# A change to a kernel

A Trainium2 kernel in Tile. Each change is traced through the code before it is run; then its result is given, and at the end why.

## The inputs

From the reference program:

~~~python
kernel_name = 'mk_adj_resnorm_d1_adj_64_67bb22'
def setup_inputs(seed: int = 0):
    np.random.seed(seed)
    _w = jnp.asarray
    def _rec_inputs():
        import jax
        import jax.numpy as jnp
        _gk = jax.random.key(seed)
        x = -0.000929 + 1 * jax.random.normal(jax.random.fold_in(_gk, 1), (8, 2048, 64), jnp.float32)
        _w = (1.0 + jnp.arange(2048, dtype=jnp.float32)) ** -0.5
        _w = _w / _w.mean()
        _pij = jnp.clip(0.00390625 * _w[:, None] * _w[None, :], 0.0, 1.0)
        _a = jax.random.uniform(jax.random.fold_in(_gk, 2), (2048, 2048)) < _pij
        adj = _a.astype(jnp.int32)
        return x, adj
    x, adj = _rec_inputs()
    def _L0_gnn_setup():
        import jax, jax.numpy as jnp
        import numpy as np
        NEG = -1e+16
        LN_EPS = 1e-05
        def _gat_layer(h, mask, b):
            scores = jnp.einsum('...nd,...md->...nm', h, h)
            scores = jnp.where(mask, scores, NEG)
            attn = jax.nn.softmax(scores, axis=-1)
            return jnp.einsum('...nm,...md->...nd', attn, h) + b
        key = jax.random.key(seed)
        ks = jax.random.split(key, 6)
        B, N, C, H, D = (8, 2048, 64, 4, 64)
        x = jax.random.normal(ks[0], (B, N, C), dtype=jnp.float32)
        graph = jax.random.randint(ks[1], (N, N), 0, 2, dtype=jnp.int32)
        bnd_h = float(np.sqrt(6.0 / (C + D)))
        Wh = jax.random.uniform(ks[2], (H, D, C), jnp.float32, -bnd_h, bnd_h)
        bh = jnp.zeros((H, D), jnp.float32)
        bnd_o = float(np.sqrt(6.0 / (H * D + D)))
        Wo = jax.random.uniform(ks[3], (D, H * D), jnp.float32, -bnd_o, bnd_o)
        bo = jnp.zeros((D,), jnp.float32)
        gamma = jnp.ones((D,), jnp.float32)
        beta = jnp.zeros((D,), jnp.float32)
        return {'x': x, 'graph': graph, 'Wh': Wh, 'bh': bh, 'Wo': Wo, 'bo': bo, 'gamma': gamma, 'beta': beta}
    _L0_gnn_all = _L0_gnn_setup()
    _L0_gnn_in = {k: v for k, v in _L0_gnn_all.items() if k in ('Wh', 'bh', 'Wo', 'bo', 'gamma', 'beta', )}
    del _L0_gnn_all
    return {
        "x": x,
        "adj": adj,
        "L0_gnn_Wh": _L0_gnn_in["Wh"],
        "L0_gnn_bh": _L0_gnn_in["bh"],
        "L0_gnn_Wo": _L0_gnn_in["Wo"],
        "L0_gnn_bo": _L0_gnn_in["bo"],
        "L0_gnn_gamma": _L0_gnn_in["gamma"],
        "L0_gnn_beta": _L0_gnn_in["beta"],
    }
~~~

## The kernel

This version passes the check below. Parts that the changes do not touch are left out, as marked.

~~~python
from contextlib import ExitStack
import math
import ml_dtypes
import concourse.bass_types as bass_types
import numpy as np
import concourse.bass as bass
import concourse.tile as tile
from concourse import mybir
from concourse.masks import make_identity
from concourse._compat import with_exitstack
F32 = mybir.dt.float32
I32 = mybir.dt.int32
# ... lines 13 to 15 left out
AF = mybir.ActivationFunctionType
OP = mybir.AluOpType
AX = mybir.AxisListType
NEG = -1e16
EPS = 1e-5
SLOPE = 0.2
# ... lines 22 to 30 stand in the diff
LOG_TOP = 83.0
LOG_LOW = -63.0
@with_exitstack
def general_kernel(ctx: ExitStack, tc: tile.TileContext, x, adj, Wh, bh, Wo, bo, gamma, beta, out):
    nc = tc.nc
    B, N, C = x.shape
    H, D, _ = Wh.shape
    P = 128
    NB = N // P
    GI = 2
    GR = GI * P
    NG = NB // GI
    HP = H // 2
    HALF = N // 2
    const = ctx.enter_context(tc.tile_pool(name="const", bufs=1))
    big = ctx.enter_context(tc.tile_pool(name="big", bufs=1))
# ... lines 47 to 49 left out
    psum = ctx.enter_context(tc.tile_pool(name="psum", bufs=2, space=bass.MemoryType.PSUM))
    def slot(dtype, name):
        return epool.tile([P, N], dtype, tag="e", name=name)
# ... lines 53 to 71 left out
    xT = {}
# ... lines 73 to 77 left out
    def transpose_x(bp, st):
        xT[bp] = big.tile([P, N], F32, tag="xT", name=f"xT{bp}", bufs=2)
# ... lines 80 to 117 left out
    class Unit:
# ... lines 119 to 146 left out
        def scores(self, g, step):
            n = self.n
            i, half = divmod(step, 2)
# ... lines 150 to 172 left out
        def values(self, g, between):
# ... lines 174 to 188 left out
            for m in range(NB):
# ... lines 190 to 193 left out
                ahead = turned(m + 1) if m + 1 < NB else None
# ... lines 195 to 201 left out
            lo, hi = slice(0, D), slice(D, 2 * D)
# ... lines 203 to 229 left out
        def finish(self, g, z):
# ... lines 231 to 238 left out
            def norm(src, tag):
                st = small.tile([P, 4, K], F32, tag="st", name=f"st{n}_{g}_{tag}", bufs=2)
                sq = work.tile([P, K, D], F32, tag="rz", name=f"sq{n}_{g}_{tag}")
                nc.vector.tensor_reduce(st[:, 0, :], src, AX.X, OP.add)
                nc.vector.tensor_scalar(st[:, 0, :], st[:, 0, :], 1.0 / D, None, OP.mult)
                nc.vector.tensor_tensor(y, src, st[:, 0, :].unsqueeze(2).to_broadcast([P, K, D]), OP.subtract)
                nc.vector.tensor_mul(sq, y, y)
                nc.vector.tensor_reduce(st[:, 1, :], sq, AX.X, OP.add)
                nc.vector.tensor_scalar(st[:, 2, :], st[:, 1, :], 1.0 / D, EPS, OP.mult, OP.add)
                nc.gpsimd.tensor_tensor(st[:, 3, :], st[:, 2, :], mhalf, OP.pow)
                nc.vector.tensor_mul(y, y, st[:, 3, :].unsqueeze(2).to_broadcast([P, K, D]))
# ... lines 250 to 269 left out
    for k, (u, g) in enumerate(todo):
# ... lines 271 to 282 left out
        if u.second and u.bp + 1 < B // 2:
# ... lines 284 to 287 left out
        def between(s):
            nonlocal rest
            if started:
                v.scores(gv, s)
            if s == 1 and rest is not None:
                rest()
# ... lines 294 to 304 stand in the diff
    B, N, C = x.shape
    H, D, _ = Wh.shape
    P = 128
    NB = N // P
    Q = B // 2
    HP = H // 2
    K1 = D + 1
    PW = 2 * K1
    ROW = Q * PW
    PO = 2 * (D + 1)
    NS = (N - HUB) // SET
    NG = NS // 2
    M = SET * H
    GM = 2 * Q * SET
    SEG, KEEP = 8, 32
    S10 = P // SET
    FIRST = 8 * S10
    NR = (NS + FIRST - 1) // FIRST
    HALFN = N // 2
# ... lines 324 to 351 stand in the diff
        for p in range(P):
            h, s = p // 32 % 2, FIRST * r + p // 64 * 32 + p % 32
            own_bits[r, p] = position[h::2]
            for k in range(SET if s < NS else 0):
                m = int(member(k, np.int64(s), NS))
                if m % 2 == h:
                    own_bits[r, p, m // 2] += N << k
    w = SEG // 2
    own_bits = own_bits.reshape(NR, P, N // 2 // w, w).transpose(0, 1, 3, 2).reshape(NR, P, N // 2)
    powers_of = np.zeros((SET, S10, 4, 4, S10), np.float32)
    for k in range(SET):
        for i in range(S10):
# ... lines 364 to 370 stand in the diff
    def quad(m):
        return 4 * m, 4
    const = ctx.enter_context(tc.tile_pool(name="const", bufs=1))
    dram = ctx.enter_context(tc.tile_pool(name="scratch", bufs=1, space=bass.MemoryType.DRAM))
    stage = ExitStack()
    early = stage.enter_context(tc.tile_pool(name="early", bufs=1))
# ... lines 377 to 380 left out
    psum = begin.enter_context(tc.tile_pool(name="psum", bufs=2, space=bass.MemoryType.PSUM))
    def two(name, tag="s", **kw):
        return psum.tile([P, 2, 512], F32, tag=tag, name=name, **kw)
    def half(k):
        return slice(k * 64, (k + 1) * 64)
    def rows_tile(name):
        return rowp.tile([P, Q, PW], F32, tag="rows", name=name)
    def sums(p):
        return slice(p * K1, (p + 1) * K1)
    nc.scalar.preload_act_table_set("natural_log_exp_and_others")
    ident = const.tile([P, P], F32, name="ident")
    make_identity(nc, ident)
    identb = const.tile([P, P], BF16, name="identb")
    nc.vector.tensor_copy(identb, ident)
    share = [const.tile([P, n], F32, name=f"share{k}") for k, n in enumerate([HALFN, HALFN, HALFN, 512, 512, HALFN])]
    wnat = share[3][:, :H * C].rearrange("p (h c) -> p h c", h=H)
    whT = early.tile([P, H * D], F32, name="whT")
    gram = early.tile([P, H, P], F32, name="gram")
    wos = share[3][:D, H * C:H * C + H * D]
    woT = early.tile([P, HP, D], F32, name="woT")
    bhp = early.tile([P, HP], F32, name="bhp")
# ... lines 402 to 408 stand in the diff
    rall2 = const.tile([P, NV + 1, 8], F32, name="rall2")
    xT = early.tile([P, Q, N], F32, name="xT")
    own = const.tile([P, Q, NS * SET], F32, name="own")
    ownh = const.tile([P, 2, 2 * HUB], F32, name="ownh")
    keysi = const.tile([P, NS], I32, name="keysi")
    index = const.tile([P, NS], I32, name="index")
    mask = const.tile([P, NS, M], U8, name="mask")
    maskh = const.tile([P, NB, HUB * H], U8, name="maskh")
    maskt = const.tile([P, NHB, HUB], U8, name="maskt")
    es = [early.tile([P, 16 * M], F32, name=f"e{k}") for k in range(2)]
    rowts = [early.tile([P, PW], F32, name=f"rowt{k}") for k in range(4)]
    over = const.tile([P, 12], F32, name="over")
    shifts = const.tile([P, 4], F32, name="shifts")
# ... lines 422 to 428 stand in the diff
        nc.vector.memset(t[:, :, 0:PW:PW - 1], 1.0)
    def load_x(i):
        t = xrow[i]
# ... lines 432 to 444 stand in the diff
    for r in range(2):
        nc.sync.dma_start(out=wnat[half(r)], in_=Wh.rearrange("h d c -> d h c"))
    load_x(0)
    for k in range(2):
        nc.sync.dma_start(out=hubraw[k], in_=adj[0:HUB, k * NCH:(k + 1) * NCH])
# ... lines 450 to 458 left out
    powers = early.tile([P, P], BF16, name="powers")
    lift_by = early.tile([P, 32], BF16, name="lift_by")
    lift_to = early.tile([P, 512], BF16, name="lift_to")
    def make_powers():
        nc.gpsimd.dma_start(out=powers, in_=powers_in.ap())
# ... lines 464 to 494 left out
    def project(ot, cat, n):
        for hp in range(HP):
            for s in range(2):
                for j in range(2):
                    h = 2 * hp + j
                    nc.tensor.matmul(cat[half(j), s, hp * n:(hp + 1) * n], whT[half(s), h * D:(h + 1) * D],
                                     ot[half(s), h, :], start=True, stop=True)
    spare = own.bitcast(BF16).rearrange("p q n -> p (q n)")
    hubm = spare[:HUB, :N]
    hubs = spare[:HUB, N:N + NS * SET]
    raws = [own.bitcast(I32).rearrange("p q n -> p (q n)")[:, k * N:(k + 1) * N] for k in (1, 2)]
    raws.append(early.tile([P, N], I32, name="raw"))
    HW = HUB * H
    HV = HW // 4
    def hub_links():
        for k in range(2):
            nc.vector.tensor_scalar(hubm[:, k * NCH:(k + 1) * NCH], hubraw[k], 1.0, 0.0, OP.min, OP.max)
        nc.vector.tensor_tensor(hubm[:, :HUB], hubm[:, :HUB], identb[:HUB, :HUB], OP.max)
    def hub_mask():
        pm = two("pm")
        for m in range(NB):
            nc.tensor.matmul(pm[:, m // 8, (m % 8) * HUB:(m % 8 + 1) * HUB], hubm[:, m * P:(m + 1) * P],
                             identb[:HUB, :HUB], start=True, stop=True)
        for k in range(2):
            dst = maskh[:, k * 8:(k + 1) * 8, :].rearrange("p m (n h) -> p (m n) h", h=H)
            src = pm[:, k, :8 * HUB].unsqueeze(2).to_broadcast([P, 8 * HUB, H])
            if k == 0:
                nc.vector.tensor_scalar(dst, src, 0.0, 255.0, OP.is_equal, OP.mult)
            else:
# ... lines 524 to 535 stand in the diff
            s0, ns = hub_sets(b)
            nc.tensor.matmul(pm[:ns * SET, b // 8, b % 8 * HUB:(b % 8 + 1) * HUB],
                             hubs[:, s0 * SET:(s0 + ns) * SET], identb[:HUB, :HUB], start=True, stop=True)
        for b0, n in ((0, 8), (8, NHB - 9), (NHB - 1, 1)):
            np_ = hub_sets(b0)[1] * SET
            nc.vector.tensor_scalar(maskt[:np_, b0:b0 + n, :].rearrange("p b n -> p (b n)"),
                                    pm[:np_, b0 // 8, b0 % 8 * HUB:(b0 % 8 + n) * HUB], 0.0, 255.0, OP.is_equal, OP.mult)
    yh = share[5].rearrange("p (t n) -> p t n", t=2)
    def hub_columns():
        py = two("pyh")
        for t in range(2):
            for h in range(H):
                nc.tensor.matmul(py[:, t, h * 2 * HUB:(h + 1) * 2 * HUB], gram[:, h, :],
                                 xT[:, 2 * t:2 * t + 2, :HUB], start=True, stop=True)
            nc.vector.tensor_copy(yh[:, t, :].rearrange("p (n h) -> p n h", h=H),
                                  py[:, t, :H * 2 * HUB].rearrange("p (h n) -> p n h", h=H))
    def turn_x(i):
        tp = two(f"px{i}")
        turn(tp[:, 0, :], xrow[i])
        nc.scalar.copy(xT[:, :, i * P:(i + 1) * P], tp[:, 0, :].rearrange("c (q n) -> c q n", q=Q))
    def hub_scores(i, t):
        sp = two(f"sh{i}_{t}")
# ... lines 558 to 587 left out
    def hub_later(t, new):
# ... lines 589 to 603 left out
        def to_table():
            z = held.pop(("zh", t))
            ph = new(f"hh{t}", "S")
            for p in range(2):
                for hp in range(HP):
                    v = z[:, hp, p, :].rearrange("d (v k m) -> d k v m", v=2, k=2)
                    nc.tensor.matmul(ph[half(p), 0, :n], woT[:, hp, :], v, start=(hp == 0), stop=(hp == HP - 1))
# ... lines 611 to 613 left out
            nc.vector.tensor_tensor(r[:n, 1:1 + P], ph[:n, 1, :P], bob[:n].rearrange("n p d -> n (p d)"), OP.add)
            dst = table2[:HUB, :].rearrange("n (q c) -> q n c", q=Q)
            for k in range(2):
                nc.sync.dma_start(out=dst[2 * t + k], in_=r[k * HUB:(k + 1) * HUB])
        return [turn_back, through_heads, to_table]
    hub_osb = {}
    keys = share[:2]
    cand = share[4][:, :SEG * KEEP]
    best = share[4][:, SEG * KEEP:SEG * KEEP + P]
    ahead = {}
    def load_adj(b):
        nc.gpsimd.indirect_dma_start(out=raws[b % len(raws)], out_offset=None, in_=adj,
                                     in_offset=bass.IndirectOffsetOnAxis(ap=rows_at[:, b:b + 1], axis=0))
    def bits_of(b):
        a = ahead[b] = early.tile([P, 2, HALFN], BF16, tag="a", name=f"a{b}", bufs=5)
        nc.gpsimd.tensor_scalar(a, raws[b % len(raws)].rearrange("p (c h) -> p h c", h=2), 1.0, 0.0, OP.min, OP.max)
    def make_keys(r, t3, new):
        blocks = range(8 * r + 4 * t3, min(8 * r + 4 * t3 + 4, NHB))
        pk = new(f"pk{r}_{t3}")
        for b in range(2):
            for h in range(2):
                c = (2 * t3 + h) * 32
                nc.tensor.matmul(pk[c:c + 32, b, :], lift_by, lift_to, start=True, stop=False, tile_position=(0, c))
            for i, t in enumerate(blocks):
                for h in range(2):
                    c = (2 * t3 + h) * 32
                    nc.tensor.matmul(pk[c:c + 32, b, :], powers[:, i * 32:(i + 1) * 32], ahead[t][:, h, b * 512:(b + 1) * 512],
                                     start=False, stop=(t == blocks[-1]), tile_position=(0, c))
        part = slice(2 * t3 * 32, (2 * t3 + 2) * 32)
        w = SEG // 2
        kv = keys[r].bitcast(I32)[part].rearrange("p (j q) -> p j q", j=w)
        nc.vector.scalar_tensor_tensor(kv, pk[part].rearrange("p b c -> p (b c)").bitcast(I32).rearrange("p (q j) -> p j q", j=w),
                                       11, kv, OP.logical_shift_left, OP.bitwise_or)
    def pick(r):
        kv = keys[r].rearrange("p (j q) -> p j q", j=SEG // 2)
        ns = SEG // 2
        todo = []
        def top(src, dst, last):
            def job():
                nc.vector.max(out=dst, in_=src)
                if not last:
                    nc.vector.match_replace(out=src, in_to_replace=dst, in_values=src, imm_value=-1.0)
            return job
        def rest_of():
            nc.vector.tensor_reduce(over[:, 2 * r + 1:2 * r + 2], cand, AX.X, OP.max)
        for j in range(ns):
            for i in range(KEEP // 8):
                k = j * KEEP + i * 8
                todo.append(top(kv[:, j, :], cand[:, k:k + 8], i == KEEP // 8 - 1))
        def merge():
            nc.vector.tensor_reduce(over[:, 2 * r:2 * r + 1], cand.rearrange("p (j k) -> p j k", k=KEEP)[:, :ns, KEEP - 1], AX.X, OP.max)
# ... lines 665 to 670 left out
        s0 = FIRST * r
        n_r = in_round[r]
        runs = [(64 * k, s0 + 32 * k, min(32, n_r - 32 * k)) for k in range((n_r + 31) // 32)]
# ... lines 674 to 678 left out
            t = work.tile([P, 8, SET], I32, tag="member", name=f"spare{r}").rearrange("p s k -> p (s k)")
# ... lines 680 to 685 left out
        def members(a, b):
            def job():
                w = b - a
                t = work.tile([P, 8, SET], I32, tag="member", name=f"member{a}")
                nc.vector.tensor_tensor(t[:, :w], keysi[:, a:b].unsqueeze(2).to_broadcast([P, w, SET]),
                                        bits.unsqueeze(1).to_broadcast([P, w, SET]), OP.bitwise_and)
                nc.vector.tensor_scalar(mask[:, a:b, :].rearrange("p s (k h) -> p (s k) h", h=H),
                                        t[:, :w].rearrange("p s k -> p (s k)").unsqueeze(2).to_broadcast([P, w * SET, H]),
                                        0.0, 255.0, OP.is_equal, OP.mult)
            return job
        for a in range(s0, s0 + n_r, 8):
            todo.append(members(a, min(a + 8, s0 + n_r)))
# ... lines 698 to 701 left out
    LEAD = 9
    RING = 4 * LEAD
    def place(s):
        return (s + 4) % NS
    def pair(s):
        return place(s) // 2
    def gather(table, s, layer, new):
        t = rows[layer, s] = new(f"g{layer}_{s}")
        bound = {} if layer == 2 and place(s) < RING else dict(bounds_check=N - 1, oob_is_err=False)
        nc.gpsimd.indirect_dma_start(out=t.rearrange("n q c -> n (q c)"), out_offset=None, in_=table,
                                     in_offset=bass.IndirectOffsetOnAxis(ap=index[:, s:s + 1], axis=0), **bound)
    def own_rows(m):
# ... lines 714 to 722 stand in the diff
            nc.tensor.matmul(cat[:, k, :n], gram[:, g % 2 * 2 + k, :], held["x", g // 2][:, :n], start=True, stop=True)
    def keep_columns(g, cat):
        n = quad(g // 2)[1] * Q * SET
        if g % 2 == 0:
            held["y", g // 2] = work.tile([P, 2 * GM, H], F32, tag="yg", name=f"y{g // 2}", bufs=2)
        nc.scalar.copy(held["y", g // 2][:, :n, g % 2 * 2:g % 2 * 2 + 2], cat[:, :, :n].rearrange("p a n -> p n a"))
    def scores(g, sp):
        xt = held.pop(("T", 1, g)).rearrange("c j (q n) -> c j q n", q=Q)
        y = held["y", g // 2][:, g % 2 * GM:(g % 2 + 1) * GM, :].rearrange("p n h -> p (n h)")
        for j in range(2):
            for q in range(Q):
                for p in range(2):
                    for r in range(2):
                        nc.tensor.matmul(sp[half(r), p, (q * 2 + j) * M:(q * 2 + j + 1) * M], xt[half(p), j, q, half(r)],
                                         y[half(p), (j * Q + q) * M:(j * Q + q + 1) * M], start=True, stop=True)
    def weigh(g, sp):
        e = es[g % 2]
        nc.vector.tensor_tensor(e[:, :16 * M].rearrange("p (a q n) -> p a q n", a=2, q=Q),
                                sp[:, :, :8 * M].rearrange("p a (q n) -> p a q n", q=Q),
                                mask[:, set0(g):set0(g) + 2, :].rearrange("p s n -> p (s n)").unsqueeze(1).unsqueeze(1)
                                .to_broadcast([P, 2, Q, 2 * M]), OP.subtract)
# ... lines 744 to 747 left out
    def values(g, op):
        e = es[g % 2]
        rw = [rows.pop((1, 2 * g + j)) for j in range(2)]
# ... lines 751 to 773 left out
    def second_maps(g, ph):
        z = held.pop(("z", g))
        for hp in range(HP):
            for p in range(2):
                src = z[:, hp].rearrange("k s (w v n) -> k v s w n", w=4, v=2)[:, p]
                dst = ph[half(p), :].rearrange("k (w s n) -> k s w n", w=4, s=2)
                nc.tensor.matmul(dst, woT[:, hp, :], src, start=(hp == 0), stop=(hp == HP - 1))
    def keep_own(g, ph):
        t = held["own", g] = work.tile([P, GM], F32, tag="own", name=f"own{g}")
        nc.vector.tensor_copy(t, ph)
        nc.gpsimd.tensor_copy(own[:, :, set0(g) * SET:(set0(g) + 2) * SET].rearrange("c q (j n) -> c j q n", j=2),
                              t.rearrange("c (j q n) -> c j q n", j=2, q=Q))
    def second_rows(g, pr):
        nc.tensor.transpose(pr, held.pop(("own", g)), ident)
    def keep_rows(g, pr):
        r = rowts[g % 4]
        nc.vector.tensor_tensor(r[:GM, 1:1 + P], pr, bob[:GM].rearrange("n p d -> n (p d)"), OP.add)
        dst = table2[HUB:, :].rearrange("(n s) (q c) -> s q n c", s=NS, q=Q)
        for j in range(2):
# ... lines 793 to 811 stand in the diff
        nc.sync.dma_start(out=table3[v], in_=t.rearrange("p b d -> p (b d)"))
    todo = {}
    def more(n):
        for _ in range(n):
            if pieces:
                b = pieces.pop(0)
# ... lines 818 to 837 left out
    more(1)
    picks = []
    def some(n):
        for _ in range(n):
# ... lines 842 to 847 left out
    for i in range(NB):
        if ROWS <= i + 4 < NB:
            start_x(i + 4)
        if i + 4 < NB:
            load_x(i + 4)
        more(1 if i < 10 or i >= 12 else 0)
        if i in (0, 9):
            nc.sync.dma_start(out=keys[i // 9].bitcast(I32), in_=own_in.ap()[i // 9])
        for _ in range(0 if i < 3 else 1 if i < 8 else 2):
            if saved <= i:
# ... lines 858 to 864 stand in the diff
                nc.gpsimd.memset(bits[:, k:k + 1], N << k)
            nc.gpsimd.memset(shifts[:, 2:3], EPS)
            nc.gpsimd.memset(ones, 1.0)
            for t in rowts + xbs[:1]:
                nc.gpsimd.memset(t, 1.0)
        for t in range(2):
            hub_scores(i, t)
            if t == 0 and i + 1 < NB:
# ... lines 873 to 896 left out
    assert saved == NB
# ... lines 898 to 902 left out
    for g in range(LOOK - 2):
        for j in range(2):
            gather(table1, 2 * g + j, 1, rows_tile)
# ... lines 906 to 908 left out
    psumk = ctx.enter_context(tc.tile_pool(name="psumk", bufs=1, space=bass.MemoryType.PSUM))
    bank = [psumk.tile([P, 512], F32, name=f"bank{k}") for k in range(2)]
    begin = ExitStack()
    psum1 = begin.enter_context(tc.tile_pool(name="psum1", reuse_waits="tile", bufs=1, space=bass.MemoryType.PSUM))
    def one(name, tag):
        return psum1.tile([P, 2, 512], F32, tag=tag, name=name)
    def late_two(name):
        return one(name, "S")
    NU = (NS + 3) // 4
    sets = [list(range(NS - 4, NS))] + [list(range(4 * u, 4 * u + 4)) for u in range(NU - 1)]
    assert NS % 8 == 4
# ... lines 920 to 926 stand in the diff
    def spread_own(u):
        w = len(sets[u])
        for p in range(2):
            src = own[half(p), :, sets[u][0] * SET:(sets[u][0] + w) * SET]
            nc.scalar.copy(bd[u % 3][half(p), :w, :, 16 * p:16 * p + SET], src.rearrange("c q (k n) -> c k q n", k=w))
    def clear_own():
# ... lines 933 to 940 stand in the diff
        nc.vector.tensor_scalar(linked, mask.rearrange("p s (k h) -> p s k h", h=H)[:, :, :, 0], 0.0, None, OP.is_equal)
    W2 = D + 2
    hub_order = [NHB] + list(range(NHB))
    oh2 = bank[1]
    def hub_block(k, t):
# ... lines 946 to 948 left out
        s0 = b * S10
        src = table2[:HUB, :] if b == NHB else table2[HUB:, :].rearrange("(k s) c -> s k c", s=NS)[s0:s0 + n // SET]
        nc.sync.dma_start(out=t.rearrange("n q c -> n (q c)")[:n], in_=src)
    def hub_scores2(k, sp):
# ... lines 953 to 955 left out
        for q in range(Q):
            if b == NHB:
                keys = ownh[:, q // 2, q % 2 * HUB:q % 2 * HUB + n]
            else:
                keys = own[:, q, b * S10 * SET:b * S10 * SET + n]
            nc.tensor.matmul(sp[:n, q * 2 * HUB:(q + 1) * 2 * HUB], keys, ownb[:, q, :, :].rearrange("c p n -> c (p n)"),
                             start=True, stop=True)
    def hub_lift2(k):
# ... lines 964 to 968 left out
        nc.vector.tensor_tensor(e[:n, :Q * 2 * HUB].rearrange("p (a n) -> p a n", a=2 * Q),
                                sp[:n, :Q * 2 * HUB].rearrange("p (a n) -> p a n", a=2 * Q),
                                m.unsqueeze(1).to_broadcast([n, 2 * Q, HUB]), OP.subtract)
        nc.scalar.activation(e[:n, :Q * 2 * HUB], e[:n, :Q * 2 * HUB], AF.Exp, bias=shifts[:n, 1:2], scale=1.0)
    def hub_values2(k):
        b = hub_order[k]
        first, last = k == 0, k == NHB
        n = HUB if b == NHB else hub_sets(b)[1] * SET
        e = esh[k % 2]
        rw = rows.pop(("h", k))
        for q in range(Q):
            for p in range(2):
                c0 = (2 * q + p) * HUB
                nc.tensor.matmul(oh2[half(p), q * W2 + p:q * W2 + p + K1], e[:n, c0:c0 + 64], rw[:n, q, sums(p)],
                                 start=(first and q == 0), stop=last, skip_group_check=True)
    def hub_step(k, sp):
        if k <= NHB:
            hub_scores2(k, sp)
# ... lines 987 to 993 stand in the diff
    todo3 = [(1, 1, 1)]
    slow = hub_later(0, one) + hub_later(1, one)
    for i in range(-3, NG + 3):
        if 0 <= i + 1 < NG:
            sp = one(f"s{i + 1}", "S")
# ... lines 999 to 1009 left out
        if 0 <= i + 2 < NG:
            t = held["T", 1, i + 2] = work.tile([P, 2, 512], F32, tag="xTg", name=f"xTg{i + 2}", bufs=3)
# ... lines 1012 to 1064 left out
        for _ in range((2 if i < 22 or i % 2 else 1) if i >= 0 else 0):
# ... lines 1066 to 1081 left out
    late = ctx.enter_context(tc.tile_pool(name="late", reuse_waits="tile", bufs=2))
    psum2 = ctx.enter_context(tc.tile_pool(name="psum2", reuse_waits="tile", bufs=1, space=bass.MemoryType.PSUM))
    def bank2(name, tag, bufs=1):
# ... lines 1085 to 1090 left out
        return psum2.tile([P, 512], F32, tag="T", name=name, bufs=3)
    def rows2(name):
        return rowt2[place(int(name[3:])) % RING]
    def gathers(u):
        for s in sets[u]:
# ... lines 1096 to 1098 left out
    for u in range(LEAD):
        gathers(u)
    def scores2(u):
        w = len(sets[u])
        sp = bank[0].rearrange("p (k n) -> p k n", k=4)
        for k, s in enumerate(sets[u]):
            xt = held["T", 2, pair(s)].rearrange("c j (q n) -> c j q n", q=Q)
            for q in range(Q):
                nc.tensor.matmul(sp[q * 32:(q + 1) * 32, k, :], bd[u % 3][:, k, q, :], xt[:, s % 2, q, :], start=True, stop=True,
                                 tile_position=(0, q * 32))
        e = held["E", u] = late.tile([P, 4, P], F32, tag="eT", name=f"eT{u}", bufs=2)
        nc.scalar.activation(e[:, :w], sp[:, :w], AF.Exp, bias=shifts[:, 1:2], scale=1.0)
    def turn_scores(u):
        w = len(sets[u])
        e = held.pop(("E", u))
        te = turned_e.rearrange("p (k n) -> p k n", k=4)
        for k in range(w):
            nc.tensor.transpose(te[:, k, :], e[:, k, :], ident)
        held["te", u] = te
    def keep_scores(u, a):
# ... lines 1119 to 1135 stand in the diff
            acts.pop(0)()
    def norm(name, i, vals, dens, nb, store):
        y = late.tile([P, 8, D], F32, tag="y", name=f"y_{name}", bufs=6)[:, :nb]
        st = late.tile([P, 2, 8], F32, tag="st", name=f"st_{name}", bufs=6)[:, :, :nb]
        xr = late.tile([P, 8, D], F32, tag="xr", name=f"xr_{name}", bufs=3)
        nc.sync.dma_start(out=xr.rearrange("p b d -> p (b d)"), in_=table3[i])
        row = lambda t: t.unsqueeze(1).to_broadcast([P, nb, D])
        col = lambda t: t.unsqueeze(2).to_broadcast([P, nb, D])
        flat = lambda t: t.rearrange("p b d -> p (b d)")
# ... lines 1145 to 1156 stand in the diff
            def job():
                nc.vector.tensor_reduce(st[:, k, :], y, AX.X, OP.add)
            return job
        def centre(k):
            def square():
                sqs[k] = late.tile([P, 8, D], F32, tag="sq", name=f"sq{k}_{name}", bufs=4)[:, :nb]
                nc.scalar.square(flat(sqs[k]), flat(y))
            def job():
                nc.vector.scalar_tensor_tensor(y, col(st[:, k, :]), -1.0 / D, y, OP.mult, OP.add)
                acts.append(square)
            return job
        def var(k):
# ... lines 1169 to 1172 left out
            def job():
                roots[k] = late.tile([P, 8], F32, tag="var", name=f"var{k}_{name}", bufs=6)[:, :nb]
                nc.vector.tensor_reduce(roots[k], sqs.pop(k), AX.X, OP.add)
                acts.append(root)
            return job
        def scale(k):
            nc.vector.tensor_tensor(y, y, col(roots[k]), OP.mult)
        def again():
            scale(0)
            nc.vector.tensor_tensor(y, y, row(gam), OP.mult)
            nc.vector.tensor_tensor(y, y, xr[:, :nb], OP.add)
        def end():
            scale(1)
# ... lines 1186 to 1204 stand in the diff
    def spread(u, parts, ahead=True):
        for k, part in enumerate(parts):
            for t in range(2):
                at = jobs.setdefault((u + k, t), [])
                if k == 0 and ahead:
                    at[:0] = part[t]
                else:
                    at.extend(part[t])
# ... lines 1213 to 1215 left out
    def turn2(u, part):
        for s in part:
            if s % 2 == 0:
                held["T", 2, pair(s)] = xts[pair(s) % 4]
# ... lines 1220 to 1222 left out
    tot = late.tile([P, 8], F32, name="tot", bufs=1)
    def range_of(k, r):
        f = r.rearrange("p g k -> p (g k)")
        nc.vector.tensor_reduce(tot[:, 2 * k:2 * k + 1], f, AX.X, OP.add)
        nc.vector.tensor_reduce(tot[:, 2 * k + 1:2 * k + 2], f, AX.X, OP.min)
        nc.vector.tensor_scalar(tot[:, 2 * k:2 * k + 1], tot[:, 2 * k:2 * k + 1], math.exp(-LOG_LOW), None, OP.is_lt)
        nc.vector.tensor_scalar(tot[:, 2 * k + 1:2 * k + 2], tot[:, 2 * k + 1:2 * k + 2], math.exp(-LOG_TOP), None, OP.is_gt)
    def lists_fit():
        nc.vector.tensor_reduce(tot[:, 4:5], over, AX.X, OP.max)
        nc.vector.tensor_scalar(tot[:, 4:5], tot[:, 4:5], LINKED, None, OP.is_lt)
    def in_limits():
        nc.vector.tensor_reduce(tot[:, 5:6], tot[:, 0:5], AX.X, OP.min)
        pf = bank1("pf")
        nc.tensor.matmul(pf[0:1, 0:1], tot[:, 5:6], ones, start=True, stop=True)
        fl = late.tile([1, 1], I32, name="fl", bufs=1)
        nc.vector.tensor_scalar(fl, pf[0:1, 0:1], P - 0.5, None, OP.is_lt)
        nc.gpsimd.dma_start(out=flag, in_=fl)
    k = 9
    spread_own(0)
    for u in range(-3, NU + 6):
        if 0 <= u < NU:
# ... lines 1244 to 1254 stand in the diff
                    job()
                spread(u + 1, parts[1:], False)
        if u == NU - 1:
            range_of(1, rall2)
            in_limits()
        if 0 <= u + 1 < NU:
# ... lines 1261 to 1263 left out
        if u in (NU, NU + 1, NU + 3):
            last = jobs.pop((u, 1), [])
            n = 1 if u == NU + 1 else len(last)
# ... lines 1267 to 1270 left out
        for _ in range(2 if u == -3 else 1):
# ... lines 1272 to 1278 left out
        if u + 3 < NU:
# ... lines 1280 to 1292 left out
def gat_kernel(tc: tile.TileContext, x, adj, Wh, bh, Wo, bo, gamma, beta, out):
    nc = tc.nc
    with tc.tile_pool(name="flags", bufs=1, space=bass.MemoryType.DRAM) as pool:
# ... lines 1296 to 1303 left out
def kernel(**inputs):
# ... lines 1305 to 1311 left out
    for name in _INS:
        a = _np.ascontiguousarray(inputs[name])
        arrays[f"in_{name}_dram"] = a
        args.append(nc.dram_tensor(f"in_{name}_dram", a.shape, _mybir.dt.from_np(a.dtype), kind="ExternalInput").ap())
    for i, (shape, dtype) in enumerate(_OUTS):
        dt = _mybir.dt.from_np(_np.dtype(dtype))
        args.append(nc.dram_tensor(f"out_{i}_dram", shape, dt, kind="ExternalOutput").ap())
# ... lines 1319 to 1323 left out
~~~

## The check

Each version is built for the chip and then run in the instruction-level simulator with its race detector on. The run must end, and the outputs must be finite and agree with the reference within bounds. A version can fail by a data race, a semaphore race, a deadlock, NaN or inf, wrong values, a read of memory that it has not written, or a refusal by the build. The simulator fills memory that was never written with NaN and refuses most reads of bytes that still belong to an earlier tile. Tile gives a tile its slot at its first write; tiles of one tag take their slots in the order in which the code first writes them, while other ready work may be reordered; a deadlock over slots is found when the kernel is built.

## Change 1, to the kernel above

~~~diff
--- before.py
+++ after.py
@@ -22,9 +22,9 @@
 FMAX = 3.4028234663852886e38
 HUB = 64
 SET = 16
-SPLIT = 64
-ROT = ((12, 44, 56, 20, 60, 4, 28, 36, 32, 40, 36, 48, 48, 28, 4, 56),
-       (20, 12, 0, 28, 16, 44, 44, 44, 36, 8, 8, 52, 52, 32, 20, 36))
+OCTETS = ((0, 2, 4, (0, 1, 2, 3, 4, 5, 6, 7, 8, 9, 10, 11, 12, 13, 14)),
+          (2, 9, 0, (14, 8, 4, 13, 11, 9, 12, 2, 10, 5, 1, 0, 6, 7, 3)),
+          (9, 16, 0, (13, 0, 6, 11, 2, 1, 9, 12, 7, 8, 5, 14, 3, 10, 4)))
 PATTERN = 0x38000000
 SHIFT1 = 78.0
 SHIFT2 = 62.0
@@ -294,11 +294,14 @@
                 rest = None
         rest = u.values(g, between)
     rest()
+def octet(g, j):
+    first, order = OCTETS[g][2:]
+    return first + 8 * order[j] if j < len(order) else 0 if first else 8 * len(order)
 def member(k, s, ns):
-    late = s >= SPLIT
-    n = np.where(late, ns - SPLIT, SPLIT)
-    first = np.where(late == (k == 0), np.where(late, SPLIT, ns - SPLIT), 0)
-    return HUB + k * ns + first + (s - np.where(late, SPLIT, 0) + np.asarray(ROT)[late * 1, k]) % n
+    s = np.asarray(s)
+    g = [i for i, o in enumerate(OCTETS) if o[0] <= k < o[1]][0]
+    at = np.array([octet(g, j) for j in range((ns + 7) // 8)])
+    return HUB + k * ns + at[s // 8] + s % 8
 @with_exitstack
 def fast_kernel(ctx: ExitStack, tc: tile.TileContext, x, adj, Wh, bh, Wo, bo, gamma, beta, out, flag):
     nc = tc.nc
@@ -324,28 +327,12 @@
     NHB = (NS + S10 - 1) // S10
     LINKED = float(np.array([PATTERN + N], np.int32).view(np.float32)[0])
     assert NS * SET == N - HUB and NS % 4 == 0 and M == HUB == 64 and GM == P
-    assert NR == 2 and len(ROT[0]) == len(ROT[1]) == SET and SPLIT == FIRST
+    assert NR == 2 and all(sorted(o[3]) == list(range(NS // 8)) for o in OCTETS) and NS % 8 == 4
     ks = np.arange(SET)
     node_at = np.concatenate([np.arange(HUB)] + [member(k, np.arange(NS), NS) for k in range(SET)])
-    assert sorted(node_at) == list(range(N)) and all(node_at[HUB::4] % 4 == 0)
-    cuts = [0] + [p for p in range(1, N) if node_at[p] != node_at[p - 1] + 1] + [N]
-    def spans(n0, n):
-        for a, b in zip(cuts, cuts[1:]):
-            node = int(node_at[a])
-            lo, hi = max(node, n0), min(node + b - a, n0 + n)
-            if lo < hi:
-                yield a + lo - node, lo, hi - lo
+    assert sorted(node_at) == list(range(N))
     row_sets = np.minimum(np.arange(NHB)[None, :] * S10 + np.arange(S10)[:, None], NS - 1)
     rows_of = np.stack([member(k, row_sets, NS) for k in range(SET)]).reshape(P, NHB)
-    quads_of = np.full((P, (NS + 7) // 8, 2), B * N // 4, np.int32)
-    for v in range((NS + 7) // 8):
-        for t in range(4):
-            for a in range(2):
-                if 8 * v + 4 * a >= NS:
-                    continue
-                for f in range(2):
-                    b = 2 * (t % 2) + t // 2 + 4 * f
-                    quads_of[t * 32 + a * SET + ks, v, f] = (b * N + member(ks, np.int64(8 * v + 4 * a), NS)) // 4
     position = np.argsort(node_at)
     own_bits = np.zeros((NR, P, N // 2), np.int64)
     for r in range(NR):
@@ -364,7 +351,9 @@
             powers_of[k, i, np.arange(4), np.arange(4), i] = 1 << k
     powers_in = nc.inline_tensor(powers_of.reshape(P, P).astype(ml_dtypes.bfloat16), name="powers_in")
     rows_in = nc.inline_tensor(np.ascontiguousarray(rows_of, np.int32), name="rows_in")
-    quads_in = nc.inline_tensor(np.ascontiguousarray(quads_of.reshape(P, -1), np.int32), name="quads_in")
+    windows_of = np.stack([(b * N + member(k, np.arange(0, NS, 8), NS)) // 4 for b in range(B) for k in range(SET)])
+    windows_in = nc.inline_tensor(np.ascontiguousarray(windows_of, np.int32), name="windows_in")
+    places_in = nc.inline_tensor(np.ascontiguousarray(position.reshape(N // P, P).T, np.int32), name="places_in")
     own_in = nc.inline_tensor(np.ascontiguousarray(own_bits, np.int32), name="own_in")
     def set0(g):
         return 2 * g
@@ -402,7 +391,7 @@
     bob = early.tile([P, 2, D], F32, name="bob")
     gam = const.tile([P, D], F32, name="gam")
     bet = const.tile([P, D], F32, name="bet")
-    table1 = dram.tile([N, ROW], F32, name="table1")
+    table1 = nc.dram_tensor("table1", (N, ROW), F32, kind="Internal").ap()
     table2 = dram.tile([N, ROW], F32, name="table2")
     NV = (NS + 7) // 8
     rall = const.tile([P, NG + 2, 8], F32, name="rall")
@@ -422,7 +411,8 @@
     ones = const.tile([P, 1], F32, name="ones")
     bits = const.tile([P, SET], I32, name="bits")
     rows_at = const.tile([P, NHB], I32, name="rows_at")
-    quads_at = const.tile([P, quads_of.shape[1] * 2], I32, name="quads_at")
+    places = const.tile([P, NB], I32, name="places")
+    windows_at = const.tile([P, (NS + 7) // 8], I32, name="windows_at")
     xrow = {}
     def start_x(i):
         t = xrow[i] = rows_tile(f"x{i}")
@@ -432,13 +422,15 @@
         for p in range(2):
             (nc.scalar if i == 0 and p else nc.sync).dma_start(
                 out=t[:, :, 1 + p * D:1 + (p + 1) * D], in_=x[p::2, i * P:(i + 1) * P, :].rearrange("q n c -> n q c"))
+    table1_parts = bass_types.dram_disjoint_views(table1, NB)
     def save_x(i):
-        for at, node, n in spans(i * P, P):
-            nc.sync.dma_start(out=table1[at:at + n, :], in_=xrow[i].rearrange("n q c -> n (q c)")[node - i * P:node - i * P + n])
+        nc.gpsimd.indirect_dma_start(out=table1_parts[i], out_offset=bass.IndirectOffsetOnAxis(ap=places[:, i:i + 1], axis=0),
+                                     in_=xrow[i].rearrange("n q c -> n (q c)"), in_offset=None)
     NCH = HALFN
     in_round = [min(FIRST, NS - FIRST * r) for r in range(NR)]
     pieces = list(range(NHB))
     nc.gpsimd.dma_start(out=rows_at, in_=rows_in.ap())
+    nc.gpsimd.dma_start(out=places, in_=places_in.ap())
     for i in range(ROWS):
         start_x(i)
     hubraw = [e.bitcast(I32)[:HUB] for e in es]
@@ -524,12 +516,16 @@
                 nc.scalar.activation(dst, src, AF.Identity, bias=shifts[:, 3:4], scale=-255.0)
     def hub_sets(b):
         return b * S10, min(S10, NS - b * S10)
+    def octets(j, n):
+        for g, (k0, k1, _, _) in enumerate(OCTETS):
+            yield slice(k0, k1), slice(octet(g, j), octet(g, j) + n)
     def hub_by_sets(c):
-        dst = hubs.rearrange("n (s k) -> n s k", k=SET)
-        for k in range(c * SET // 4, (c + 1) * SET // 4):
-            for at, node, n in spans(HUB + k * NS, NS):
-                a = at - HUB - k * NS
-                nc.gpsimd.tensor_copy(dst[:, a:a + n, k], hubm[:, node:node + n])
+        dst = hubs.rearrange("n (s k) -> n k s", k=SET)
+        src = hubm[:, HUB:].rearrange("n (k s) -> n k s", s=NS)
+        for j in range(4 * c, min(4 * c + 4, (NS + 7) // 8)):
+            n = min(8, NS - 8 * j)
+            for k, at in octets(j, n):
+                nc.gpsimd.tensor_copy(dst[:, k, 8 * j:8 * j + n], src[:, k, at])
     def hub_mask_sets():
         pm = two("pms")
         for b in range(NHB):
@@ -714,9 +710,10 @@
         s0, w = quad(m)
         t = held["x", m] = work.tile([P, 2 * GM], F32, tag="xo", name=f"xo{m}", bufs=2)
         dst = t[:, :w * Q * SET].rearrange("c (s q k) -> c q s k", s=w, q=Q)
-        for k in range(SET):
-            n0 = int(member(k, np.int64(s0), NS))
-            nc.gpsimd.tensor_copy(dst[:, :, :, k], xT[:, :, n0:n0 + w])
+        src = xT[:, :, HUB:].rearrange("c q (k s) -> c q s k", s=NS)
+        for k, at in octets(s0 // 8, 8 if s0 + 8 <= NS else NS - s0):
+            at = slice(at.start + s0 % 8, at.start + s0 % 8 + w)
+            nc.gpsimd.tensor_copy(dst[:, :, :, k], src[:, :, at, k])
     def columns(g, cat):
         n = quad(g // 2)[1] * Q * SET
         for k in range(2):
@@ -793,19 +790,19 @@
             (nc.scalar if j and g >= NG - 2 else nc.sync).dma_start(out=dst[set0(g) + j], in_=r[j * Q * SET:(j + 1) * Q * SET])
     xbs = [early.tile([P, 8, D], F32, name="xb"), share[5][:, :8 * D].rearrange("p (b d) -> p b d", b=8)]
     table3 = dram.tile([NV + 1, P, 8 * D], F32, name="table3")
-    x_quads = x.rearrange("b (g n) c -> (b g) (n c)", n=4)
-    out_parts = bass_types.dram_disjoint_views(out, 2 * NV + 1)
-    def quad_index(v, f):
-        return bass.IndirectOffsetOnAxis(ap=quads_at[:, 2 * v + f:2 * v + f + 1], axis=0)
+    def windows(dram, v):
+        w = min(8, NS - 8 * v)
+        return bass.AP(tensor=dram.tensor, offset=dram.offset, ap=[[4 * D, B * N // 4 - w // 4 + 1], [1, w * D]]), slice(0, w)
+    def window_index(v):
+        return bass.IndirectOffsetOnAxis(ap=windows_at[:, v:v + 1], axis=0)
     def load_own(v):
         t = xbs[v % len(xbs)]
         if v == NV:
             for p in range(2):
                 nc.sync.dma_start(out=t[half(p), :Q], in_=x[p::2, :HUB, :].rearrange("q n c -> n q c"))
             return
-        for f in range(2):
-            nc.gpsimd.indirect_dma_start(out=t[:, 4 * f:4 * f + 4].rearrange("p w d -> p (w d)"), out_offset=None, in_=x_quads,
-                                         in_offset=quad_index(v, f), bounds_check=B * N // 4 - 1, oob_is_err=False)
+        src, w = windows(x, v)
+        nc.gpsimd.indirect_dma_start(out=t[:, w].rearrange("p s d -> p (s d)"), out_offset=None, in_=src, in_offset=window_index(v))
     def add_beta(v):
         t = xbs[v % len(xbs)]
         nc.vector.tensor_tensor(t, t, bet.unsqueeze(1).to_broadcast([P, 8, D]), OP.add)
@@ -858,7 +855,7 @@
                 save_x(saved)
                 saved += 1
         if i == 9:
-            nc.sync.dma_start(out=quads_at, in_=quads_in.ap())
+            nc.sync.dma_start(out=windows_at, in_=windows_in.ap())
             nc.gpsimd.memset(rall[:, NG:, :], 1.0)
             nc.gpsimd.memset(rall2, 1.0)
             for k in range(SET):
@@ -920,7 +917,7 @@
     def side(u):
         return (u - 1) % 2 if u else 0
     bd = [t.rearrange("p (k q n) -> p k q n", k=4, q=Q) for t in (share[2][:, :512], share[2][:, 512:], share[4])]
-    es2 = [t.rearrange("p (b k n) -> p b k n", b=2 * Q, k=4) for t in share[:2]]
+    es2 = [t[:, :4 * Q * 48].rearrange("p (m n) -> p m n", n=48) for t in share[:2]]
     esh = [share[5][:, k * 512:(k + 1) * 512] for k in range(2)]
     ownb = share[3][:, :Q * 2 * HUB].rearrange("c (q p n) -> c q p n", q=Q, p=2)
     linked = maskh[:, 1:9, :].rearrange("p m n -> p (m n)")[:, :NS * SET].rearrange("p (s k) -> p s k", k=SET)
@@ -933,8 +930,6 @@
         nc.vector.memset(ownb, 0.0)
         for p in range(2):
             nc.vector.tensor_copy(ownb[half(p), :, p, :], ownh[half(p)].rearrange("c t (k n) -> c (t k) n", k=2))
-    def clear_ends():
-        nc.vector.memset(es2[0][:, :, :, SET:], 1.0)
     def link():
         for k in (slice(0, RING - 4), slice(NS - 4, NS)):
             nc.vector.tensor_scalar(index[:, k], index[:, k], N - 1, None, OP.bitwise_and)
@@ -987,7 +982,7 @@
             hub_lift2(k)
         if 0 < k <= NHB + 1:
             hub_values2(k - 1)
-    ahead_of_second = ([clear_own] + [lambda t=t: nc.vector.memset(t, 0.0) for t in bd + es2] + [clear_ends, link] +
+    ahead_of_second = ([clear_own] + [lambda t=t: nc.vector.memset(t, 0.0) for t in bd + es2] + [link] +
                        [lambda u=u: spread_own(u) for u in range(1, 3)])
     picks = rest
     ready, done = FIRST, FIRST
@@ -1119,17 +1114,18 @@
         w = len(sets[u])
         te = held.pop(("te", u))
         on = linked[:, sets[u][0]:sets[u][0] + w, :]
-        nc.vector.tensor_tensor(es2[a][:, :, :w, a * SET:(a + 1) * SET], te.rearrange("p k (b n) -> p b k n", n=16)[:, :, :w, :SET],
-                                on.unsqueeze(1).to_broadcast([P, 2 * Q, w, SET]), OP.mult)
-    def values2(op, sets, e, a, more):
+        for p in range(2):
+            dst = es2[a][:, :w * Q, 32 * p:32 * p + SET].rearrange("s (k q) n -> s k q n", q=Q)
+            nc.vector.tensor_tensor(dst, te.rearrange("s k (q p n) -> s k q p n", p=2, n=SET)[:, :w, :, p],
+                                    on.unsqueeze(2).to_broadcast([P, w, Q, SET]), OP.mult)
+    def values2(op, sets, e):
         for k, s in enumerate(sets):
             rw = rows.pop((2, s))
-            for f in range(2):
-                for t in range(4):
-                    q, p = 2 * f + t % 2, t // 2
-                    nc.tensor.matmul(op[t * 32:(t + 1) * 32, f, k * W2 + p:k * W2 + p + K1], e[:, 2 * q + p, k, :],
-                                     rw[:, q, sums(p)], start=(a == 0 and k == 0), stop=(k >= more), skip_group_check=True,
-                                     tile_position=(0, t * 32))
+            for p in range(2):
+                for q in range(Q):
+                    nc.tensor.matmul(op[q * 32:(q + 1) * 32, k * W2 + p:k * W2 + p + K1], e[:, k * Q + q, 16 * p:16 * p + 32],
+                                     rw[:, q, sums(p)], start=(k == 0 and p == 0), stop=(p == 1), skip_group_check=True,
+                                     tile_position=(0, q * 32))
     acts = []
     def catch_up():
         while acts:
@@ -1145,12 +1141,15 @@
         sqs, roots = {}, {}
         def first():
             r = rall2[:, i, :nb]
-            for p in range(2):
-                nc.vector.reciprocal(r[half(p)] if len(dens.shape) < 4 else r[half(p)].rearrange("p (f w) -> p f w", f=2),
-                                     dens[half(p), ..., p * K1])
-            nc.vector.tensor_tensor(y if len(vals.shape) < 4 else y.rearrange("p (f w) d -> p f w d", f=2), vals,
-                                    col(r) if len(vals.shape) < 4 else
-                                    r.rearrange("p (f w) -> p f w", f=2).unsqueeze(3).to_broadcast([P, 2, nb // 2, D]), OP.mult)
+            if len(vals.shape) < 4:
+                for p in range(2):
+                    nc.vector.reciprocal(r[half(p)], dens[half(p), :, p * K1])
+                nc.vector.tensor_tensor(y, vals, col(r), OP.mult)
+                return
+            rw = r.rearrange("p (f w) -> p f w", w=4)
+            nc.vector.tensor_reduce(rw, dens[:, :, :, 0:K1 + 1:K1], AX.X, OP.add)
+            nc.vector.reciprocal(rw, rw)
+            nc.vector.tensor_tensor(y.rearrange("p (f w) d -> p f w d", w=4), vals, rw.unsqueeze(3).to_broadcast([P, nb // 4, 4, D]), OP.mult)
         def act():
             nc.vector.scalar_tensor_tensor(flat(y), flat(y), SLOPE, flat(y), OP.mult, OP.max)
         def mean(k):
@@ -1186,19 +1185,25 @@
             store(y)
         return [([first], []), ([act, mean(0), centre(0)], []), ([], [var(0)]), ([], [again]),
                 ([mean(1), centre(1)], []), ([], [var(1)]), ([], [end])]
+    out_parts = bass_types.dram_disjoint_views(out, NV + 1)
     def norm_sets(v, op):
-        w = min(4, NS - 8 * v)
+        n = min(2, (NS - 8 * v) // 4)
         def store(y):
-            for f in range(2):
-                quads = out_parts[2 * v + f].rearrange("b (g n) c -> (b g) (n c)", n=4)
-                nc.gpsimd.indirect_dma_start(out=quads, out_offset=quad_index(v, f), in_=y[:, 4 * f:4 * f + 4].rearrange("p w d -> p (w d)"),
-                                             in_offset=None, bounds_check=B * N // 4 - 1, oob_is_err=False)
-        view = op[:, :, :4 * W2].rearrange("p f (w c) -> p f w c", w=4)[:, :, :w]
-        return norm(f"s{v}", v, view[:, :, :, 1:1 + D], view, 2 * w, store)
+            w = min(8, NS - 8 * v)
+            if 2 * v + 2 + LEAD >= NU:
+                dst, _ = windows(out_parts[v], v)
+                nc.gpsimd.indirect_dma_start(out=dst, out_offset=window_index(v), in_=y.rearrange("p s d -> p (s d)"), in_offset=None)
+                return
+            for k in range(SET):
+                n0 = int(member(k, np.int64(8 * v), NS))
+                nc.sync.dma_start(out=out_parts[v][:, n0:n0 + w, :].rearrange("b s d -> b (s d)"),
+                                  in_=y[k::SET].rearrange("p s d -> p (s d)"))
+        view = op[:, :n, :4 * W2].rearrange("p f (w c) -> p f w c", w=4)
+        return norm(f"s{v}", v, view[:, :, :, 1:1 + D], view, 4 * n, store)
     def norm_hub(op):
         def store(y):
             for p in range(2):
-                nc.sync.dma_start(out=out_parts[2 * NV][p::2, :HUB, :].rearrange("q n c -> n q c"), in_=y[half(p)])
+                nc.sync.dma_start(out=out_parts[NV][p::2, :HUB, :].rearrange("q n c -> n q c"), in_=y[half(p)])
         view = op[:, :4 * W2].rearrange("p (q c) -> p q c", q=Q)
         return norm("h", NV, view[:, :, 1:1 + D], view, Q, store)
     jobs = {}
@@ -1244,11 +1249,9 @@
             a = side(u)
             if a == 0:
                 op = bank2(f"o2_{u}", "O")
-            values2(op, sets[u], es2[a], a, len(sets[u + 1]) if a == 0 and u else 0)
+            values2(op[:, a, :], sets[u], es2[a])
             if u + LEAD < NU:
                 gathers(u + LEAD)
-            if u == 0:
-                nc.vector.memset(es2[0][:, :, :, SET:], 0.0)
             if a == 1 or u == 0:
                 parts = norm_sets((u - 1) // 2 if u else NV - 1, op)
                 for job in parts[0][0]:
~~~

### Trace

1. The hunks in order:
   - `ROT`/`SPLIT` become `OCTETS`; `octet` is added and `member` is rewritten (node order).
   - `spans`, `cuts` and `quads_of` go; `windows_of` [128,16] and `places_in` [128,16] arrive.
   - `table1` changes from a DRAM pool tile to `nc.dram_tensor`.
   - `quads_at` becomes `places` and `windows_at`.
   - `save_x` becomes one indirect scatter on gpsimd through `table1_parts`.
   - `hub_by_sets` and `own_rows` copy by octets.
   - `load_own` gathers one window per partition.
   - `es2` becomes [P,16,48], and `clear_ends` and a later memset go.
   - `keep_scores`, `values2`, `first` and `norm_sets` take a new layout: `op[:, a, :]` holds one unit per bank index.
   - `out_parts` has NV+1 views.

2. Is the node order a permutation? N=2048, so NS=(2048-64)/16=124, NS//8=15 and NV=16. Group 0 has first=4, so j=0..14 gives 4,12,...,116 and j=15 gives 0. The 4-wide tail then fills 0..3. Groups 1 and 2 use 8*order[j] and put the tail at 120. Sorting both orders by hand gives 0..14 in each. All 124 places are covered once, and the assert on `node_at` holds.

3. Is `member` legal at every call? `row_sets` is clamped to 123, and 123//8=15 lies inside `at`. Every remaining caller passes a scalar k. The only array-k caller was `quads_of`, which is removed. Closed.

4. Are the windows in bounds? Starts are 64+124k+at, with `at` a multiple of 4, so division by 4 is exact. For w=8 the worst start is k=15: 64+1860+112=2036, ending at 2044. For b=7 the index is (14336+2036)/4=4093, below the view's 4096-2+1=4095 rows. For v=15 and w=4, start 2044 gives index 4095 in 4096 rows. Dropping `bounds_check` is therefore harmless. The view's rows are 4*D apart and 8*D long, so addressing must use the axis step. The construction states that step explicitly, `[[4 * D, ...], [1, w * D]]`. The builder's coefficient is not printed, and a remainder of doubt stays here.

5. Does `save_x` put nodes in the right rows? `position=argsort(node_at)` gives the table row of a node. `position.reshape(16,128).T` puts node i*128+p at [p,i], and `places[:, i:i+1]` drives xrow[i] partition p. Indices are unique, which meets the Trainium skill's DMA rule that scatter indices in one DMA must not repeat. `places` is loaded near the start, before any save.

6. Does anything order the `table1` gathers after the sixteen scatters? All are issued from gpsimd, and the Trainium skill says two DMAs on one queue are not ordered, so a semaphore is required. Writes go to `table1_parts[i]` and reads to `table1`. Tile generates waits from access history. The existing `dram_disjoint_views(out, ...)` would be pointless if raw DRAM tensors were untracked, which suggests that they are tracked. By their name the views are declared disjoint among themselves, over the parent that was handed in. Whether a parent read meets the view writes lies in the helper, which is not printed. No printed line shows a lost edge.

7. `hub_by_sets`: j=4c..4c+3. For c=3, j=15 gives n=4. Source slices for the tail are 0:4 in group 0 and 120:124 elsewhere, and destination 120:124. With c=0..3 all 16 octets are written. Both APs have two free dims.

8. `own_rows`: with m=1, s0=4, so octets(0,8) yields 4:12 for group 0; adding s0%8=4 gives 8:12, and node 64+8 equals member(0,4). At m=29, s0=116, n=8 and j=14. At m=30, s0=120 and n=4. Operands are [128,4,4,kn] with three free dims, SBUF to SBUF on gpsimd. Closed.

9. `es2` size: 4*4*48=768 columns, within share[0] and share[1] at 1024. The full view is zeroed in `ahead_of_second`. `keep_scores` writes columns 0..15 for p=0 and 32..47 for p=1, so 16..31 stays zero. `te` splits 128 as (q p n)=4*2*16, matching `bd`, which places 16*p inside quadrant q. `on` broadcasts to [P,4,4,16]. The removed `clear_ends` and later memset served the old a-dependent columns, which no longer exist.

10. `values2`: with p=0, lhsT is columns 0..31 = data then zeros; with p=1, columns 16..47 = zeros then data. The output partition is q*32+16p+n = b*16+n with b=2q+p, exactly the row order of `windows_of`. Columns for k=0: p=0 writes 0..64 (denominator, values) and p=1 writes 1..65 (values, denominator).

11. Is accumulation sound? `start` is set at k=0, p=0 once per quadrant q. The Trainium skill's PSUM page says it clears the whole bank for that quadrant. Then k=0, p=1 adds on columns 1..64, where the other half's rows contribute zero, and overwrites column 65. For k=1, p=0 writes 66..130 over clear bits and p=1 adds on 67..130. The last, k=3, ends at 3*66+65=263. No column leaks, since k's p=1 column 65 ends before 66. Each a indexes its own slice of op. The shape inside `bank2` is left out, but the earlier use `op[.., f, k*W2..]` with f=0,1 already needed two such slices.

12. Denominator: `0:K1+1:K1` is 0:66:65, columns 0 and 65. One carries the sum and the other an exact zero in each partition half. Both are written in all 32 rows, because the lhsT is 32 wide. So the reduce gives the true denominator and no reciprocal of zero arises from the layout. The reduce has one PSUM input and an SBUF output. The multiply has one PSUM tensor input.

13. Unit loop: u=0 computes sets 120..123 into a=0, v=15, n=(124-120)//4=1, nb=4, so the unwritten second slice is not read. u=1 has side 0, u=2 side 1, v=0, sets 0..7, nb=8. u=30 gives v=14. y index f*4+w equals the set offset, matching xr from `table3[v]`. For v=15, xb slots 4..7 hold older data from v=13 and `xr[:, :nb]` skips them.

14. `store`: 2v+11>=31 means v>=10 uses the indirect window. For v=0..9, sixteen DMAs write [8,512] from `y[k::SET]`, partitions k, k+16, ..., k+112, which is b=0..7. The partition step is in dim 0 only, as the Trainium skill's DMA page asks, and the destination is eight consecutive nodes from n0. For v=15, y is [128,256] and w=4. Each node is written once, and the hub uses view NV=16 of 17.

15. Could the scatter on gpsimd make a slot cycle? `start_x` takes row slots that earlier `save_x` calls help to free, and those calls need their own rows and `places`. No circular need appears in the printed lines. Space: `places` 64 B plus `windows_at` 64 B replace 128 B, so there is no growth.

16. Should the new order overflow a neighbour list, `lists_fit` lowers the flag check and the general path answers, so that is not a wrong value.

17. Weighing: the layout arithmetic closes throughout. The riskiest new access is the gather from `table1` after writes through `table1_parts`. What supports it is tracking of raw DRAM, already implied by the `out` views. Second is the overlapping window AP, whose step is given explicitly. The forecast is a pass, with a race on `table1` the leading alternative.

Verdict before the run: it passes the check (chance of passing: 69 in 100).

### Result

The version was refused by the build.

~~~text
AssertionError: indirect_dma_start: the indexed AP [[256, 4095], [1, 512]] (in_ when in_offset is given, out when out_offset is given) must be contiguous. The chip reads each indexed row at base + index * (product of the sizes after the offset axis) and ignores the AP's strides. Index a contiguous view instead, for example flatten the tensor and multiply the indices by the real row stride.
  line 1323, in kernel: gat_kernel(tc, *args)
  line 1301, in gat_kernel: fast_kernel(tc, x, adj, Wh, bh, Wo, bo, gamma, beta, out, flag)
  line 1027, in fast_kernel: load_own((i - 18) // 2)
  line 805, in load_own: nc.gpsimd.indirect_dma_start(out=t[:, w].rearrange("p s d -> p (s d)"), out_offset=None, in_=src, in_offset=window_index(v))
~~~

## Trying a fix

The build refuses the gather of `load_own(0)`, reached at i=18. `windows(x, 0)` has w=8, B*N//4=4096 and D=64, so its AP is `[[256, 4095], [1, 512]]`: rows of 512 elements only 256 apart. The message says the chip multiplies an index by the product of the sizes after the axis, 512, so index g would land at twice the intended distance. The new line `ap=[[4 * D, ...], [1, w * D]]` set this off; step 4 trusted that stride. The late scatter in `norm_sets` uses the same view and has the same fault. Starts are multiples of 4 nodes, but not all of 8, so one contiguous view of 8-node rows cannot serve. One repair is contiguous 4-node rows, addressed at g and g+1. Spent `places` can hold g+1 without a larger constant tile.

~~~diff
--- before.py
+++ after.py
@@ -354,4 +354,5 @@
     windows_of = np.stack([(b * N + member(k, np.arange(0, NS, 8), NS)) // 4 for b in range(B) for k in range(SET)])
     windows_in = nc.inline_tensor(np.ascontiguousarray(windows_of, np.int32), name="windows_in")
+    nexts_in = nc.inline_tensor(np.ascontiguousarray(windows_of + 1, np.int32), name="nexts_in")
     places_in = nc.inline_tensor(np.ascontiguousarray(position.reshape(N // P, P).T, np.int32), name="places_in")
     own_in = nc.inline_tensor(np.ascontiguousarray(own_bits, np.int32), name="own_in")
@@ -791,9 +792,8 @@
     xbs = [early.tile([P, 8, D], F32, name="xb"), share[5][:, :8 * D].rearrange("p (b d) -> p b d", b=8)]
     table3 = dram.tile([NV + 1, P, 8 * D], F32, name="table3")
-    def windows(dram, v):
-        w = min(8, NS - 8 * v)
-        return bass.AP(tensor=dram.tensor, offset=dram.offset, ap=[[4 * D, B * N // 4 - w // 4 + 1], [1, w * D]]), slice(0, w)
-    def window_index(v):
-        return bass.IndirectOffsetOnAxis(ap=windows_at[:, v:v + 1], axis=0)
+    def quads(dram):
+        return dram.rearrange("b (g n) c -> (b g) (n c)", n=4)
+    def window_index(v, f):
+        return bass.IndirectOffsetOnAxis(ap=(places if f else windows_at)[:, v:v + 1], axis=0)
     def load_own(v):
         t = xbs[v % len(xbs)]
@@ -802,6 +802,7 @@
                 nc.sync.dma_start(out=t[half(p), :Q], in_=x[p::2, :HUB, :].rearrange("q n c -> n q c"))
             return
-        src, w = windows(x, v)
-        nc.gpsimd.indirect_dma_start(out=t[:, w].rearrange("p s d -> p (s d)"), out_offset=None, in_=src, in_offset=window_index(v))
+        for f in range(min(8, NS - 8 * v) // 4):
+            nc.gpsimd.indirect_dma_start(out=t[:, 4 * f:4 * f + 4].rearrange("p s d -> p (s d)"), out_offset=None,
+                                         in_=quads(x), in_offset=window_index(v, f))
     def add_beta(v):
         t = xbs[v % len(xbs)]
@@ -893,4 +894,5 @@
     hub_values(*pend)
     assert saved == NB
+    nc.gpsimd.dma_start(out=places, in_=nexts_in.ap())
     rest = [job for job in picks if getattr(job, "later", False)]
     for job in picks:
@@ -1186,5 +1188,5 @@
         return [([first], []), ([act, mean(0), centre(0)], []), ([], [var(0)]), ([], [again]),
                 ([mean(1), centre(1)], []), ([], [var(1)]), ([], [end])]
-    out_parts = bass_types.dram_disjoint_views(out, NV + 1)
+    out_parts = bass_types.dram_disjoint_views(out, 2 * NV + 1)
     def norm_sets(v, op):
         n = min(2, (NS - 8 * v) // 4)
@@ -1192,6 +1194,7 @@
             w = min(8, NS - 8 * v)
             if 2 * v + 2 + LEAD >= NU:
-                dst, _ = windows(out_parts[v], v)
-                nc.gpsimd.indirect_dma_start(out=dst, out_offset=window_index(v), in_=y.rearrange("p s d -> p (s d)"), in_offset=None)
+                for f in range(w // 4):
+                    nc.gpsimd.indirect_dma_start(out=quads(out_parts[v + f * (NV + 1)]), out_offset=window_index(v, f),
+                                                 in_=y[:, 4 * f:4 * f + 4].rearrange("p s d -> p (s d)"), in_offset=None)
                 return
             for k in range(SET):
~~~

Both indexed views become [4096, 256] with step 256, so the contiguity assertion holds. For w=8 the largest g is 4093 and g+1 is 4094; w=4 uses only g, at most 4095. `places` is rewritten after all sixteen saves were issued, and Tile orders that write against their reads. Second-half scatters use views 17 to 31; the hub keeps 16. No SBUF tile grows. The hidden risks are `table1` tracking through its views and the new PSUM layout, so a pass is likelier than not. Chance of passing: 68 in 100.

The patched version passed the check.

The pass confirms contiguous four-node rows at g and g+1. It cures the fault for the check, both in `load_own` and in the late scatter; the patched version was not run on a chip. It takes one more DMA for each eight-wide window that is gathered or scattered by index, and the rewrite of `places` adds a wait on the saves. The forecast's "views 17 to 31" is false: indirect second halves start at v=10, so they use 27 to 31. "reached at i=18" rests on a left-out condition.

## Why change 1 failed

An indexed AP must be contiguous, because the distance between indexed rows comes from the sizes after the axis and not from a stride; the error message states this. Before the change both sides met the rule: `x_quads` and `quads` flattened four nodes with `"b (g n) c -> (b g) (n c)"`, so a row's step equalled its length, and an eight-wide window took two indices.

On a chip. The build refuses this version, so no program exists and nothing reaches a chip.

The trace in hindsight. Step 4 went wrong. It saw the overlap, "The view's rows are 4*D apart and 8*D long", then wrote "so addressing must use the axis step", because "The construction states that step explicitly". A written stride does not show that an indirect DMA uses it. Step 17 repeated that to set aside its second risk.

The removed lines were the clue: `x_quads` and `quads` had rows whose length equals their step. Trying index 17, the window of b=0, k=0, v=0, exposes the difference: the intended element is 17×256=4352, but row length 512 gives 8704.

Step 4's claim that dropping `bounds_check` was harmless rested on the 256 step too. Step 14 accepted the same view on the store side, `windows(out_parts[v], v)`, which overlaps for v=10 to 14; at v=15, w=4 makes it contiguous.

The leading alternative was a race between `table1_parts` writes and `table1` gathers. The patched version leaves those accesses as they were, and it passed. Its rewrite of `places` is also issued from gpsimd and waits for the saves, which may order later gathers behind them, so the pass alone does not show that change 1 without that rewrite is free of this race.

To carry over. When a change gives an indirect DMA a new indexed access pattern, check that the pattern is contiguous, so that the step of the indexed axis equals the product of the sizes after it, and count the indices in units of that product, since the message states that the pattern's strides are ignored.
